# Full-height contraction for the row-maximum score matmuls, with the shift rows of the query stack zeroed by DMA from a DRAM block

A Trainium2 kernel in raw Bass, reviewed for correctness before it was run.

## The reference

~~~python
import numpy as np
import jax
import jax.numpy as jnp
def _softmax(x, axis=-1):
    return jax.nn.softmax(x, axis=axis)
def _gelu(x):
    return jax.nn.gelu(x, approximate=True)
def _silu(x):
    return jax.nn.silu(x)
def _sigmoid(x):
    return jax.nn.sigmoid(x)
def _layernorm(x, axis=-1, eps=1e-05):
    m = jnp.mean(x, axis=axis, keepdims=True)
    v = jnp.var(x, axis=axis, keepdims=True)
    return (x - m) / jnp.sqrt(v + eps)
def _scatter_add(tgt, idx, src, axis=0):
    return tgt.at[idx].add(src)
def _segment_sum(src, seg, n):
    return jax.ops.segment_sum(src, seg, n)
kernel_name = 'mk_xattn_seq_d1_seqx_r2_8ccbed'
def setup_inputs(seed: int=0):
    np.random.seed(seed)
    _w = jnp.asarray
    def _rec_inputs():
        import jax
        import jax.numpy as jnp
        _rk = jax.random.key(seed)
        x = -0.0002928 + 1 * jax.random.normal(jax.random.fold_in(_rk, 1), (32, 512, 512), jnp.float32)
        _lenS = 512 - jax.random.randint(jax.random.fold_in(_rk, 7), (32,), 0, max(1, 512 // 4) + 1, jnp.int32)
        _lenS2 = 512 - jax.random.randint(jax.random.fold_in(_rk, 8), (32,), 0, max(1, 512 // 4) + 1, jnp.int32)
        _ctx_1024P = jax.random.normal(jax.random.fold_in(_rk, 11), (32, 16, 512), jnp.float32)
        _ctx_1024c = jax.random.dirichlet(jax.random.fold_in(_rk, 511), 0.3 * jnp.ones((16,), jnp.float32), (32, 512))
        _ctx_1024t = jnp.einsum('bsk,bkd->bsd', _ctx_1024c, _ctx_1024P)
        _ctx_1024t = _ctx_1024t * jax.lax.rsqrt(jnp.mean(jnp.square(_ctx_1024t)) + 1e-12) * 0.953939
        ctx_1024 = 2.81802e-05 + 1.00001 * (_ctx_1024t + 0.3 * jax.random.normal(jax.random.fold_in(_rk, 611), (32, 512, 512), jnp.float32))
        return (x, ctx_1024)
    x, ctx_1024 = _rec_inputs()
    def _L0_xattn_setup():
        import jax, jax.numpy as jnp
        import numpy as np
        D_Q = 512
        D_KV = 512
        D_ATTN = 512
        NUM_HEADS = 16
        D_HEAD = D_ATTN // NUM_HEADS
        def layer_norm(x, gamma, beta, eps=1e-05):
            mu = jnp.mean(x, axis=-1, keepdims=True)
            var = jnp.var(x, axis=-1, keepdims=True)
            return (x - mu) * jax.lax.rsqrt(var + eps) * gamma + beta
        key = jax.random.key(seed)
        ks = jax.random.split(key, 10)
        B, N_q, N_kv = (4, 512, 2048)
        s_q = 1.0 / np.sqrt(D_Q)
        s_kv = 1.0 / np.sqrt(D_KV)
        s_a = 1.0 / np.sqrt(D_ATTN)
        return {'q': jax.random.normal(ks[0], (B, N_q, D_Q), jnp.float32), 'kv': jax.random.normal(ks[1], (B, N_kv, D_KV), jnp.float32), 'q_norm_g': jnp.ones((D_Q,), jnp.float32), 'q_norm_b': jnp.zeros((D_Q,), jnp.float32), 'kv_norm_g': jnp.ones((D_KV,), jnp.float32), 'kv_norm_b': jnp.zeros((D_KV,), jnp.float32), 'Wq': jax.random.normal(ks[2], (D_Q, D_ATTN), jnp.float32) * s_q, 'Wk': jax.random.normal(ks[3], (D_KV, D_ATTN), jnp.float32) * s_kv, 'Wv': jax.random.normal(ks[4], (D_KV, D_ATTN), jnp.float32) * s_kv, 'Wo': jax.random.normal(ks[5], (D_ATTN, D_Q), jnp.float32) * s_a, 'bo': jnp.zeros((D_Q,), jnp.float32)}
    _L0_xattn_all = _L0_xattn_setup()
    _L0_xattn_in = {k: v for k, v in _L0_xattn_all.items() if k in ('q_norm_g', 'q_norm_b', 'kv_norm_g', 'kv_norm_b', 'Wq', 'Wk', 'Wv', 'Wo', 'bo')}
    del _L0_xattn_all
    return {'x': x, 'ctx_1024': ctx_1024, 'L0_xattn_q_norm_g': _L0_xattn_in['q_norm_g'], 'L0_xattn_q_norm_b': _L0_xattn_in['q_norm_b'], 'L0_xattn_kv_norm_g': _L0_xattn_in['kv_norm_g'], 'L0_xattn_kv_norm_b': _L0_xattn_in['kv_norm_b'], 'L0_xattn_Wq': _L0_xattn_in['Wq'], 'L0_xattn_Wk': _L0_xattn_in['Wk'], 'L0_xattn_Wv': _L0_xattn_in['Wv'], 'L0_xattn_Wo': _L0_xattn_in['Wo'], 'L0_xattn_bo': _L0_xattn_in['bo']}
def reference(x, ctx_1024, L0_xattn_q_norm_g, L0_xattn_q_norm_b, L0_xattn_kv_norm_g, L0_xattn_kv_norm_b, L0_xattn_Wq, L0_xattn_Wk, L0_xattn_Wv, L0_xattn_Wo, L0_xattn_bo):
    import jax
    import jax.numpy as jnp
    def _L0_xattn_ref(q, kv, q_norm_g, q_norm_b, kv_norm_g, kv_norm_b, Wq, Wk, Wv, Wo, bo):
        import jax, jax.numpy as jnp
        import numpy as np
        D_Q = 512
        D_KV = 512
        D_ATTN = 512
        NUM_HEADS = 16
        D_HEAD = D_ATTN // NUM_HEADS
        def layer_norm(x, gamma, beta, eps=1e-05):
            mu = jnp.mean(x, axis=-1, keepdims=True)
            var = jnp.var(x, axis=-1, keepdims=True)
            return (x - mu) * jax.lax.rsqrt(var + eps) * gamma + beta
        B, N_q, _ = q.shape
        N_kv = kv.shape[1]
        qn = layer_norm(q, q_norm_g, q_norm_b)
        kvn = layer_norm(kv, kv_norm_g, kv_norm_b)
        Q = (qn @ Wq).reshape(B, N_q, NUM_HEADS, D_HEAD).transpose(0, 2, 1, 3)
        K = (kvn @ Wk).reshape(B, N_kv, NUM_HEADS, D_HEAD).transpose(0, 2, 1, 3)
        V = (kvn @ Wv).reshape(B, N_kv, NUM_HEADS, D_HEAD).transpose(0, 2, 1, 3)
        scores = jnp.einsum('bhqd,bhkd->bhqk', Q, K) / jnp.sqrt(jnp.float32(D_HEAD))
        attn = jax.nn.softmax(scores, axis=-1)
        ctx = jnp.einsum('bhqk,bhkd->bhqd', attn, V)
        ctx = ctx.transpose(0, 2, 1, 3).reshape(B, N_q, D_ATTN)
        out = q + jax.nn.gelu(ctx @ Wo + bo, approximate=False)
        return out
    x = _L0_xattn_ref(x, ctx_1024, L0_xattn_q_norm_g, L0_xattn_q_norm_b, L0_xattn_kv_norm_g, L0_xattn_kv_norm_b, L0_xattn_Wq, L0_xattn_Wk, L0_xattn_Wv, L0_xattn_Wo, L0_xattn_bo)
    return x
_drawn_inputs = setup_inputs
def setup_inputs(seed=0):
    import zlib
    import numpy as np
    out = dict(_drawn_inputs(seed))
    spreads = {'L0_xattn_q_norm_g': (1.0, 0.6),
     'L0_xattn_q_norm_b': (0.0, 0.76),
     'L0_xattn_kv_norm_g': (1.0, 0.2),
     'L0_xattn_kv_norm_b': (0.0, 0.1),
     'L0_xattn_bo': (0.0, 0.1)}
    factors = {}
    for name, (base, spread) in spreads.items():
        noise = np.random.default_rng([zlib.crc32(name.encode()), seed]).standard_normal(out[name].shape)
        drawn = base * np.exp(spread * noise) if base else spread * noise
        out[name] = jnp.asarray(drawn.astype(out[name].dtype))
    for name, factor in factors.items():
        out[name] = (out[name] * factor).astype(out[name].dtype)
    return out
~~~

## The kernel before

This version passed the check below.

Parts that the change does not touch are left out, as marked.

~~~python
from contextlib import ExitStack
import concourse.bass as bass
from concourse import mybir
ALU = mybir.AluOpType
ACT = mybir.ActivationFunctionType
AX_X = mybir.AxisListType.X
AX_XY = mybir.AxisListType.XY
F32 = mybir.dt.float32
F32R = mybir.dt.float32r
P = 128
D = 512
NC = D // P
HEADS = 16
DH = D // HEADS
NZ = D // DH
HU = P // DH
NU = HEADS // HU
KROWS = 3 * DH
SROW = KROWS
SHIFTS = P - SROW
SCALE = float(DH) ** -0.5
EPS = 1e-5
TERMS = ((0, 0), (0, 1), (1, 0))
PARTS = 6
CHUNKS = len(TERMS) * NC // PARTS
NGEN = 3
NSCORE = 4
OVER_BATCH = ("v", "o", "gelu", "res_add", "store", "res", "load", "ln", "la", "lv", "norm", "x", "first_res", "ob")
ORDER = {
# ... lines 30 to 56 left out
    ),
    "sp": (
        "load*8 rq rk store res",
        "rq rk store res store",
        "store first_res rk rq first_res",
        "rq rk",
    ),
}
# ... lines 65 to 86 left out
PLAN_OF_ALL = {engine: items(engine) for engine in ORDER}
PLAN = PLAN_OF_ALL
# ... lines 89 to 92 left out
PLAN_OF_HEAD = {engine: [sorted(step, key=head_rank) if s == 2 else sorted(step, key=head_rank_of_scores) if s == 3 else step
# ... lines 94 to 105 left out
            assert _n < NC or _kind != "v" or _i == _s and _j < _at
AFTER_ST = []
for _s in range(NU):
    _last = PLAN["pe"][_s].index(("st", NC - 1, HU - 1))
    AFTER_ST.append(next(_n for _kind, _n, _part in PLAN["pe"][_s][_last:] if _kind == "pv"))
SCORES = [[(_kind, HU * _n + _part) for _kind, _n, _part in PLAN["pe"][_s] if _kind in ("st", "s")] for _s in range(NU)]
SCORE_AT = {(_s, *_item): _i for _s in range(NU) for _i, _item in enumerate(SCORES[_s])}
PER_STEP = 2 * NC * HU
GEN = []
GEN_AT = {}
for _s in range(NU):
    for _kind, _n, _part in PLAN["pe"][_s]:
        if _part == 0 and _kind in ("v", "o", "x"):
            GEN_AT[(_kind, _n)] = len(GEN)
            GEN.append((_kind, {"v": _s // (NU - 1), "o": -1, "x": 1}[_kind], _n, 2 * NC if _kind == "x" else NC))
        if _part == 0 and _kind in ("q", "k", "m", "z"):
            _off = _s + {"q": 2, "k": 2, "m": 1, "z": -1}[_kind]
            GEN_AT[(_kind, _off % NU)] = len(GEN)
            GEN.append((_kind, _off // NU, _off % NU, NU))
def bank_before(i, count, banks):
    batch, at = divmod(i, count)
    return i - banks if at >= banks else batch * count - 1 - (count - 1 - at) % banks
def build(nc, x, ctx_in, q_g, q_b, kv_g, kv_b, wq, wk, wv, wo, bo, out):
    B = x.shape[0]
    with ExitStack() as es:
        def sb(name, shape, dt=F32):
            return es.enter_context(nc.sbuf_tensor(name, shape, dt))
        def ps(name):
            return es.enter_context(nc.psum_tensor(name, [P, D], F32))
        def sem(name):
            return es.enter_context(nc.semaphore(name))
        w_hl = {n: sb(f"w_{n}", [P, 2, NC, D], F32R) for n in "qkvo"}
        q_stack = sb("q_stack", [P, 2, HU, D], F32R)
        k_stack = sb("k_stack", [P, 2, HU, D], F32R)
        q_nat = sb("q_nat", [P, 2, D], F32R)
        k_nat = sb("k_nat", [P, 2, D], F32R)
        xt = {"x": sb("xT", [P, 2, NC, D], F32R), "c": sb("cT", [P, 2, NC, D], F32R)}
        v_sb = sb("v_sb", [P, NC, D])
        probs = sb("probs", [P, NC, HU, D])
        ctx_hl = sb("ctx_hl", [P, 2, NU, D], F32R)
        ctx_n = sb("ctx_n", [P, D])
        tok = sb("tok", [P, 2 * NC, D])
        res = sb("res", [P, 2, D])
        act_out = sb("act_out", [P, D])
        bias_all = sb("bias_all", [P, D])
        z_inv = sb("z_inv", [P, NZ])
        ident = sb("ident", [P, P])
        ones = sb("ones", [P, P])
        maxes = sb("maxes", [P, 2, P])
# ... lines 155 to 158 left out
        chunk_mask = sb("chunk_mask", [P, NC])
        head_mask = sb("head_mask", [P, HU])
        stats = sb("stats", [P, 8, 6])
        moments = sb("moments", [P, 8, 2])
# ... lines 163 to 167 left out
        minus_half = sb("minus_half", [P, 1])
        bias_q = sb("bias_q", [P, NU])
        bias_k = sb("bias_k", [P, NU])
        bias_v = sb("bias_v", [P, NU])
        norm_rows = sb("norm_rows", [4 * NC, P])
        norm_cols = sb("norm_cols", [P, 4, NC])
        score = [ps(f"score{i}") for i in range(NSCORE)]
        ctx_ps = ps("ctx")
        gen = [ps(f"gen{i}") for i in range(NGEN)]
        full = {k: sem(f"{k}_in_psum") for k in "vomzxqk"}
        free = {k: sem(f"{k}_out_of_psum") for k in "vomzxqk"}
        st_full = sem("st_full")
        s_full = sem("s_full")
        exp_done = sem("exp_done")
        max_done = sem("max_done")
        pv_done = sem("pv_done")
        q_hi = sem("q_hi")
        k_hi = sem("k_hi")
        x_hi = sem("x_hi")
        max_cut_done = sem("max_cut_done")
        max_copied = sem("max_copied")
        shift_rows = sem("shift_rows")
        mask_made = sem("mask_made")
        stack_used = sem("stack_used")
        q_stacked = sem("q_stacked")
        k_stacked = sem("k_stacked")
        pool_added = sem("pool_added")
        ctx_read = sem("ctx_read")
        ctx_hi = sem("ctx_hi")
        ctx_split = sem("ctx_split")
        res_loaded = [sem(f"res_loaded{i}") for i in range(2)]
        act_out_free = sem("act_out_free")
        stored = [sem(f"stored{i}") for i in range(2)]
        tile_loaded = [sem(f"tile_loaded{i}") for i in range(8)]
        ln_stats = sem("ln_stats")
        ln_aggr = sem("ln_aggr")
        ln_var = sem("ln_var")
        ln_rstd = sem("ln_rstd")
        ln_done = sem("ln_done")
        ln_shift = sem("ln_shift")
        z_inverted = sem("z_inverted")
        z_spread = sem("z_spread")
        consts = sem("consts")
        w_loaded = {n: sem(f"w_{n}_loaded") for n in "qkvo"}
        cols_loaded = sem("cols_loaded")
        bias_mm = sem("bias_mm")
        bias_row = sem("bias_row")
        bias_turned = sem("bias_turned")
        bias_cols = sem("bias_cols")
# ... lines 217 to 229 left out
        out_v = out.rearrange("b (i p) d -> (b i) p d", p=P)
        def known(b):
            return isinstance(b, int)
        def raw(ap):
            return ap.bitcast(F32)
        def valid(b):
            return not known(b) or 0 <= b < B
        def wait(eng, s, value):
            assert known(value) or value.min_val > 0
            if not known(value) or value > 0:
                eng.wait_ge(s, value)
        def last(b):
            return known(b) and b == B - 1
        def last_bank(n):
            if n < 2:
# ... lines 245 to 252 left out
        def gen_bank(eng, b, kind, n):
            back = bank_before(GEN_AT[(kind, n)], len(GEN), NGEN)
            while back > -3 * len(GEN):
                kind2, off, n2, per = GEN[back % len(GEN)]
                b2 = b + off + back // len(GEN)
                if valid(b2):
                    wait(eng, free[kind2], b2 * per + n2 + 1)
                    break
                back = bank_before(back, len(GEN), NGEN)
            return gen_at(kind, n)
        def score_at(s, kind, i):
            return score[(PER_STEP * s + SCORE_AT[(s, kind, i)]) % NSCORE]
        def score_bank(eng, b, s, kind, i):
            back = bank_before(PER_STEP * s + SCORE_AT[(s, kind, i)], PER_STEP * NU, NSCORE)
            while back > -2 * PER_STEP * NU:
                b2, s2 = b + back // (PER_STEP * NU), back % (PER_STEP * NU) // PER_STEP
                kind2, i2 = SCORES[s2][back % PER_STEP]
                b3, u3 = unit(b2, s2, 0 if kind2 == "st" else 1)
                if valid(b3):
                    wait(eng, exp_done if kind2 == "st" else max_done, 16 * (NU * b3 + u3) + i2 + 1)
                    break
                back = bank_before(back, PER_STEP * NU, NSCORE)
            return score_at(s, kind, i)
        def restack(eng, u, nat, stack, parts, done):
            for third, part in parts:
                eng.dma_start(raw(stack[DH * third:DH * (third + 1), u % 2, :, :]),
                              raw(nat[:, part, :])).then_inc(done, 16)
        def by_head(name, ap):
            return ap.rearrange("p (u j d) -> p u j d", j=HU, d=DH) if name in "qk" else ap
        def scaled(name, c):
            return v_sb[:, c, :] if name == "q" else tok[:, c, :]
        def by_dim(name, ap):
            return ap.rearrange("p (u d j) -> p u j d", j=HU, d=DH) if name in "qk" else ap
        def all_batches(eng, batch):
            batch(-1)
            batch(0)
            with eng.Fori(1, B - 1) as b:
                batch(b)
            batch(B - 1)
            batch(B)
        block = es.enter_context(nc.Block())
        @block.sync
        def _(sp):
            def prepare(b, s):
                if (b, s) == (-1, 1):
                    for n, (name, w) in enumerate((("q", wq), ("k", wk), ("v", wv), ("o", wo))):
                        sp.dma_start(probs[:, n], w.rearrange("(c p) n -> p c n", p=P)).then_inc(w_loaded[name], 16)
            def load_tile(b, i):
                if valid(b - 1):
                    wait(sp, full["x"], 8 * (b - 1) + i + 1)
                src = x_v[NC * b + i] if i < NC else c_v[NC * b + i - NC]
                sp.dma_start(tok[:, i, :], src).then_inc(tile_loaded[i], 16)
            def load_residual(b, i):
                if last(b):
                    wait(sp, full["x"], 8 * (B - 1) + i + 1)
                    sp.dma_start(tok[:, i, :], x_v[NC * b + i]).then_inc(tile_loaded[i], 16)
                    return
                wait(sp, stored[i % 2], 16 * (2 * b + i // 2))
                sp.dma_start(res[:, i % 2, :], x_v[NC * b + i]).then_inc(res_loaded[i % 2], 16)
            def batch(b):
                PLAN = plan_of(b)
                for s in range(NU):
                    if known(b):
                        prepare(b, s)
                    b1, u1 = unit(b, s, 1)
                    b2, u2 = unit(b, s, 2)
                    for kind, n, part in PLAN["sp"][s]:
                        if kind == "load" and valid(b + 1):
                            load_tile(b + 1, n)
                        if kind in ("rq", "rk") and valid(b2) and not (kind == "rq" and known(b) and (b, s) == (-1, 2)):
                            which = kind[1]
                            wait(sp, free[which], NU * b2 + u2 + 1)
                            wait(sp, stack_used, NU * b2 + u2 + 1)
                            if which == "q":
                                restack(sp, u2, q_nat, q_stack, ((0, 0), (1, 0), (2, 1)), q_stacked)
                            else:
                                restack(sp, u2, k_nat, k_stack, ((0, 0), (1, 1), (2, 0)), k_stacked)
                        if kind == "res" and valid(b - 1) and not last(b - 1):
                            load_residual(b - 1, 2 + n)
                        if kind == "first_res" and valid(b):
                            load_residual(b, n)
                            if last(b):
                                load_residual(b, n + 2)
                        if kind == "store" and valid(b - 1):
                            wait(sp, act_out_free, 4 * (b - 1) + n + 2)
                            src = tok[:, n, :] if last(b - 1) else res[:, n % 2, :]
                            sp.dma_start(out_v[NC * (b - 1) + n], src).then_inc(stored[n % 2], 16)
            all_batches(sp, batch)
            for i in range(2):
                sp.wait_ge(stored[i], 16 * 2 * B)
        @block.gpsimd
        def _(pool):
            pool.memset(ident[:], 0.0).then_inc(consts, 1)
            pool.memset(ones[:], 1.0).then_inc(consts, 1)
            pool.memset(minus_half[:], -0.5).then_inc(consts, 1)
            pool.memset(low_row[:], 0.0).then_inc(consts, 1)
            pool.memset(cut_sign[:], 1.0).then_inc(consts, 1)
            pool.memset(act_out[:], 0.0).then_inc(act_out_free, 1)
            pool.wait_ge(consts, 5)
            pool.affine_select(out=ident[:], in_=ident[:], compare_op=ALU.not_equal, fill=1.0, base=0,
                               pattern=[[-1, P]], channel_multiplier=1).then_inc(consts, 1)
            pool.wait_ge(consts, 6)
            pool.affine_select(out=cut_sign[:], in_=cut_sign[:], compare_op=ALU.is_ge, fill=-1.0,
                               base=SROW + SHIFTS // 2 - 1, pattern=[[0, 1]], channel_multiplier=-1).then_inc(consts, 1)
            pool.wait_ge(consts, 7)
            pool.affine_select(out=low_row[:], in_=low_row[:], compare_op=ALU.is_ge, fill=1.0,
                               base=SROW + SHIFTS // 2 - 1, pattern=[[0, 1]], channel_multiplier=-1).then_inc(consts, 1)
            def prepare(b, s):
                if (b, s) == (-1, 2):
# ... lines 362 to 371 left out
            def add(t, n):
                c, half = n // 2, n % 2
                heads = slice(HU // 2 * half, HU // 2 * (half + 1))
                wait(pool, exp_done, 16 * t + HU * (c + 1) + 2 * (half + 1))
                wait(pool, pv_done, 4 * t + c + 2)
                if c > 0:
# ... lines 378 to 380 left out
            def batch(b):
                PLAN = plan_of(b)
                for s in range(NU):
                    if known(b):
                        prepare(b, s)
                    bp, up = unit(b, s, -1)
                    for kind, n, part in PLAN["pool"][s]:
# ... lines 388 to 398 left out
                        if kind == "res_add" and valid(b - 1) and not last(b - 1):
                            wait(pool, free["o"], 4 * (b - 1) + n + 1)
                            wait(pool, res_loaded[n % 2], 16 * (2 * (b - 1) + n // 2 + 1))
                            pool.tensor_tensor(res[:, n % 2], res[:, n % 2], act_out[:], ALU.add).then_inc(act_out_free, 1)
                        if kind == "split" and valid(bp):
                            wait(pool, ctx_hi, NU * bp + up + 1)
                            pool.tensor_tensor(ctx_hl[:, 1, up], ctx_n[:], raw(ctx_hl[:, 0, up]),
                                               ALU.subtract).then_inc(ctx_split, 1)
            all_batches(pool, batch)
        @block.scalar
        def _(act):
# ... lines 410 to 442 left out
            def batch(b):
                PLAN = plan_of(b)
                for s in range(NU):
                    t = NU * b + s
                    b1, u1 = unit(b, s, 1)
                    b2, u2 = unit(b, s, 2)
                    bp, up = unit(b, s, -1)
                    for kind, n, part in PLAN["act"][s]:
                        if kind in ("q", "k") and known(b) and kind == first_of(PLAN, "act", s):
                            prepare(b, s)
                        if kind == "st" and valid(b):
                            if n < 3 and part % 2 == 0:
                                wait(act, pool_added, 6 * (t - 1) + 2 * n + part // 2 + 1)
                            if n == 3 and part == 0:
                                wait(act, full["z"], t)
                            i = HU * n + part
                            wait(act, st_full, 16 * t + i + 1)
                            act.activation(probs[:, n, part, :], score_at(s, "st", i)[:], ACT.Exp,
# ... lines 461 to 465 left out
                            act.activation(ctx_hl[:, 0, up, :], ctx_n[:], ACT.Identity).then_inc(ctx_hi, 1)
                        bv = b + (s == NU - 1)
                        if kind == "v" and valid(bv):
                            wait(act, full["v"], 4 * bv + n + 1)
                            wait(act, pv_done, 16 * (bv - 1) + 12 + n + 1)
                            act.activation(v_sb[:, n, :], gen_at("v", n)[:], ACT.Identity).then_inc(free["v"], 1)
                        if kind == "gelu" and valid(b - 1):
                            wait(act, o_biased, 4 * (b - 1) + n + 1)
                            if not last(b - 1):
                                wait(act, act_out_free, 4 * (b - 1) + n + 1)
                            dst = v_sb[:, n, :] if last(b - 1) else act_out[:]
                            act.activation(dst, o_bank(b - 1, n)[:], ACT.Gelu).then_inc(free["o"], 1)
                        if kind == "norm" and valid(b + 1):
                            tile = tok[:, n, :]
                            wait(act, ln_shift, 8 * (b + 1) + n + 1)
                            act.activation(tile, tile, ACT.Identity, bias=neg_shift[:, n:n + 1],
                                           scale=rstd[:, n:n + 1]).then_inc(ln_done, 1)
                        if kind == "x" and valid(b + 1):
                            wait(act, full["x"], 8 * (b + 1) + n + 1)
                            act.activation(xt["x" if n < NC else "c"][:, 0, :, P * (n % NC):P * (n % NC + 1)],
                                           gen_at("x", n)[:].rearrange("p (c n) -> p c n", c=NC),
                                           ACT.Identity).then_inc(x_hi, 1)
                        if kind == "q" and valid(b2):
                            wait(act, full["q"], NU * b2 + u2 + 1)
                            wait(act, q_stacked, 48 * (NU * b2 + u2))
                            act.activation(q_nat[:, 0, :], gen_at("q", u2)[:], ACT.Identity,
                                           bias=bias_q[:, u2:u2 + 1]).then_inc(q_hi, 1)
                            if known(b) and (b, s) == (-1, 2):
                                act.wait_ge(q_hi, 1)
                                act.wait_ge(stack_used, 1)
                                restack(act, u2, q_nat, q_stack, ((0, 0), (1, 0)), q_stacked)
                                act.wait_ge(free["q"], 1)
                                act.dma_start(raw(q_stack[2 * DH:3 * DH, u2 % 2, :, :]),
                                              raw(q_nat[:, 1, :])).then_inc(q_stacked, 16)
                        if kind == "k" and valid(b2):
                            wait(act, full["k"], NU * b2 + u2 + 1)
                            wait(act, k_stacked, 48 * (NU * b2 + u2))
                            if known(b) and (b, s) == (-1, 2):
                                act.wait_ge(bias_cols, 2)
                            act.activation(k_nat[:, 0, :], gen_at("k", u2)[:], ACT.Identity,
                                           bias=bias_k[:, u2:u2 + 1]).then_inc(k_hi, 1)
                        if kind == "mh" and valid(b1):
                            wait(act, full["m"], NU * b1 + u1 + 1)
                            wait(act, free["m"], NU * b1 + u1)
                            act.activation(max_cut[SROW:P, :], gen_at("m", u1)[SROW:P, 0:P], ACT.Identity,
                                           scale=cut_sign[SROW:P, 0:1]).then_inc(max_cut_done, 1)
                        if kind == "mx" and valid(b1):
                            wait(act, free["m"], NU * b1 + u1 + 1)
                            act.activation(q_stack[SROW:P, u1 % 2, :, P * n:P * (n + 1)],
                                           raw(max_hl[SROW:P, :]).unsqueeze(1).to_broadcast([SHIFTS, HU, P]),
                                           ACT.Identity, scale=chunk_mask[SROW:P, n:n + 1]).then_inc(shift_rows, 1)
            all_batches(act, batch)
        @block.vector
        def _(dve):
            dve.memset(maxes[:], 0.0)
            dve.memset(z_inv[:], 1.0).then_inc(stack_used, 2)
            dve.wait_ge(consts, 8)
            dve.tensor_reduce(chunk_mask[:], ident[:].rearrange("p (g c) -> p c g", c=NC), AX_X,
                              ALU.add).then_inc(mask_made, 1)
            dve.tensor_reduce(head_mask[:], ident[:].rearrange("p (g h c) -> p h g c", h=HU, c=NC), AX_XY,
                              ALU.add).then_inc(mask_made, 1)
            dve.wait_ge(cols_mm, 1)
            dve.tensor_copy(norm_cols[:], score[3][:, 0:4 * NC].rearrange("p (n c) -> p n c", c=NC)).then_inc(cols_ready, 1)
            def low_weights(n, name, gain):
                for c in range(NC):
                    dve.wait_ge(w_hi, NC * n + c + 1)
                    dst, high = w_hl[name][:, 1, c, :], raw(w_hl[name][:, 0, c, :])
                    if name in "qk":
                        dve.tensor_tensor(dst, scaled(name, c), high, ALU.subtract).then_inc(w_ready, 1)
# ... lines 535 to 539 left out
            def bias_row_out(n):
                dve.wait_ge(bias_mm, n + 1)
                dve.tensor_copy(res[0:1, n, :].rearrange("p (u d j) -> p u j d", j=HU, d=DH),
                                score[n][0:1, :].rearrange("p (u j d) -> p u j d", j=HU, d=DH)).then_inc(bias_row, 1)
            def heads_of_stack(slot):
                dve.tensor_copy(k_stack[SROW:P, slot, :, :],
                                head_mask[SROW:P, :].unsqueeze(2).to_broadcast([SHIFTS, HU, D])).then_inc(mask_made, 1)
            def bias_column_out(n, dst):
                dve.wait_ge(bias_turned, n + 1)
# ... lines 549 to 570 left out
            def low_part(dst, psum, hi, done, bias=None):
                if bias is None:
                    dve.tensor_tensor(dst, psum, raw(hi), ALU.subtract).then_inc(done, 1)
                else:
                    dve.scalar_tensor_tensor(out=dst, in0=psum, scalar=bias, in1=raw(hi), op0=ALU.add,
                                             op1=ALU.subtract).then_inc(done, 1)
            def batch(b):
                PLAN = plan_of(b)
                for s in range(NU):
                    b1, u1 = unit(b, s, 1)
                    b2, u2 = unit(b, s, 2)
                    bp, up = unit(b, s, -1)
                    t1, t2, tp = NU * b1 + u1, NU * b2 + u2, NU * bp + up
                    for kind, n, part in PLAN["dve"][s]:
                        if kind in ("q", "k") and known(b) and kind == first_of(PLAN, "dve", s):
                            prepare(b, s)
                        if kind == "s" and valid(b1):
                            i = NC * n + part
                            if i == 0:
                                wait(dve, full["m"], t1 - 1)
                            wait(dve, s_full, 16 * t1 + i + 1)
                            dve.tensor_reduce(maxes[:, u1 % 2, SROW + i:SROW + i + 1], score_at(s, "s", i)[:], AX_X, ALU.max,
                                              negate=True).then_inc(max_done, 1)
                        if kind == "zt" and valid(bp):
                            wait(dve, full["z"], tp + 1)
# ... lines 596 to 630 left out
                        if kind == "ob" and valid(b - 1):
# ... lines 632 to 634 left out
                            for i in range(max(n - 1, 0), NC if n == NC - 1 else n):
                                if last(b - 1):
                                    wait(dve, free["o"], 4 * (b - 1) + i + 1)
                                    wait(dve, tile_loaded[i], 16 * (B + 1))
                                    dve.tensor_tensor(tok[:, i, :], tok[:, i, :], v_sb[:, i, :],
                                                      ALU.add).then_inc(act_out_free, 1)
                        if kind == "q" and valid(b2):
                            wait(dve, q_hi, t2 + 1)
# ... lines 643 to 648 left out
                        if kind == "md" and valid(b1):
                            wait(dve, max_done, 16 * (t1 + 1))
                            dve.tensor_reduce(maxes[:, u1 % 2, SROW + SHIFTS // 2:P],
                                              maxes[:, u1 % 2, SROW:SROW + SHIFTS // 2].unsqueeze(2), AX_X,
                                              ALU.max).then_inc(max_copied, 1)
                        if kind == "ml" and valid(b1):
                            wait(dve, max_cut_done, t1 + 1)
                            wait(dve, shift_rows, NC * t1)
                            dve.scalar_tensor_tensor(out=max_hl[SROW:P, :], in0=gen_at("m", u1)[SROW:P, 0:P],
                                                     scalar=low_row[SROW:P, 0:1], in1=raw(max_cut[SROW:P, :]),
# ... lines 659 to 661 left out
        def _(pe):
            pe.wait_ge(consts, 8)
            pe.wait_ge(cols_loaded, 16 * 4)
            pe.matmul(score[3][:, 0:4 * NC], norm_rows[:], ident[0:4 * NC, 0:4 * NC], start=True, stop=True,
                      is_transpose=True).then_inc(cols_mm, 1)
            def bias_row_chunk(n, name, shift, c):
                if c == 0:
# ... lines 669 to 673 left out
            def bias_column(n):
                pe.wait_ge(bias_row, n + 1)
                for u in range(NU):
                    mm = pe.matmul(score[2 + n][:, u:u + 1], res[0:1, n, P * u:P * (u + 1)],
                                   ones[0:1, 0:1], start=True, stop=True)
                mm.then_inc(bias_turned, 1)
            def prepare(kind, b, s):
# ... lines 681 to 696 left out
                if (kind, b, s) == ("v", -1, 3):
# ... lines 698 to 700 left out
                    for u in range(NU):
                        pe.matmul(ctx_ps[:, :], bias_v[:, u:u + 1].to_broadcast([P, P]), probs[:, 3, u, :],
                                  start=(u == 0), stop=False)
                    pe.matmul(ctx_ps[:, :], ones[0:1, :], bias_all[0:1, :], start=False, stop=True).then_inc(bo_mm, 1)
                if kind == "v" and b + s // (NU - 1) == 0:
                    pe.wait_ge(w_ready, 12)
# ... lines 707 to 719 left out
            def row_sums(bank, chunks):
                for i, c in enumerate(chunks):
                    for j in range(HU):
                        mm = pe.matmul(bank[DH * j:DH * (j + 1), :], ones[:, 0:DH], probs[:, c, j, :], start=(i == 0),
                                       stop=(i == len(chunks) - 1))
# ... lines 725 to 728 left out
                    mm = pe.matmul(bank[:, :], stationary(hs, c), moving(hm, c), start=(i == 0),
                                   stop=(i == len(TERMS) * NC - 1))
                return mm
            def batch(b):
                PLAN = plan_of(b)
                for s in range(NU):
                    b1, u1 = unit(b, s, 1)
                    b2, u2 = unit(b, s, 2)
                    bp, up = unit(b, s, -1)
                    t, t1, t2, tp = NU * b + s, NU * b1 + u1, NU * b2 + u2, NU * bp + up
                    for kind, n, part in PLAN["pe"][s]:
                        if kind in ("q", "k") and part == 0 and known(b) and kind == first_of(PLAN, "pe", s):
                            prepare("q", b, s)
                        if kind in ("v", "st", "k") and (n, part) == (0, 0) and known(b):
                            prepare(kind, b, s)
                        if kind == "st" and valid(b):
                            i = HU * n + part
                            if i == 0:
                                wait(pe, shift_rows, NC * (t + 1))
                            pe.matmul(score_bank(pe, b, s, "st", i)[:, :], k_stack[:, s % 2, part, P * n:P * (n + 1)],
                                      q_stack[:, s % 2, part, :], start=True, stop=True).then_inc(st_full, 1)
                        if kind == "s" and valid(b1):
                            i = NC * n + part
                            if i == 0:
                                wait(pe, q_stacked, 48 * (t1 + 1))
                                wait(pe, k_stacked, 48 * (t1 + 1))
                            pe.matmul(score_bank(pe, b, s, "s", i)[:, :], q_stack[0:KROWS, u1 % 2, n, P * part:P * (part + 1)],
                                      k_stack[0:KROWS, u1 % 2, n, :], start=True, stop=True).then_inc(s_full, 1)
                        if (kind, n) == ("pv", 0) and last(b) and s == NU - 1:
                            wait(pe, ctx_split, NU * B - 2)
                            for kind2, count in (("z", NU * B - 1), ("m", NU * B), ("q", NU * B), ("k", NU * B),
                                                 ("x", 2 * NC * B), ("v", NC * B), ("o", NC * (B - 1))):
                                wait(pe, free[kind2], count)
                            last_products((0, 1), (0, 1))
                        if (kind, n) == ("pv", 1) and last(b) and s == NU - 1:
                            wait(pe, exp_done, 16 * NU * B)
                            row_sums(gen_at("z", NU - 1), range(NC))
                        if kind == "pv" and valid(b):
                            wait(pe, exp_done, 16 * t + 8 * n + 8)
                            if n == 0:
                                wait(pe, ctx_read, t)
                            if s == 0:
                                wait(pe, free["v"], 4 * b + 2 * n + 2)
                            for c in (2 * n, 2 * n + 1):
                                for j in range(HU):
                                    lo = P * s + DH * j
                                    mm = pe.matmul(ctx_ps[DH * j:DH * (j + 1), :], v_sb[:, c, lo:lo + DH],
                                                   probs[:, c, j, :], start=(c == 0), stop=(c == NC - 1))
                                    if n == AFTER_ST[s] and c % 2 == 0 and j == 0:
                                        mm.then_inc(stack_used, 1)
                                mm.then_inc(pv_done, 1)
                        if kind == "z" and valid(bp):
# ... lines 781 to 810 left out
                        if kind == "x" and valid(b + 1):
                            bank = gen_bank(pe, b, "x", n)
                            wait(pe, ln_done, 8 * (b + 1) + n + 1)
                            for c in range(NC):
                                mm = pe.matmul(bank[:, P * c:P * (c + 1)],
                                               tok[:, n, P * c:P * (c + 1)], ident[:], start=True,
                                               stop=True, is_transpose=True)
                            mm.then_inc(full["x"], 1)
                            if known(b) and b == -1 and n >= NC:
                                if n == NC:
                                    pe.wait_ge(cols_ready, 1)
                                bias_row_chunk(0, "q", 1, n - NC)
                        if kind in ("q", "k") and valid(b2):
                            bank = gen_bank(pe, b, kind, u2) if part == 0 else gen_at(kind, u2)
                            if part == 0 and u2 == 0:
                                wait(pe, free["x"], 8 * b2 + (NC if kind == "q" else 2 * NC))
                            src = xt["x" if kind == "q" else "c"]
                            if known(b) and (b, s) == (-1, 2) and CHUNKS * part == 2 * NC:
                                pe.wait_ge(w_ready, NC if kind == "q" else 2 * NC)
                            mm = product(bank, lambda h, c: w_hl[kind][:, h, c, P * u2:P * (u2 + 1)],
                                         lambda h, c: src[:, h, c, :], part)
                            if part == PARTS - 1:
                                mm.then_inc(full[kind], 1)
                        if kind == "m" and valid(b1):
                            bank = gen_bank(pe, b, "m", u1)
                            wait(pe, max_copied, t1 + 1)
                            pe.matmul(bank[:, 0:P],
                                      maxes[:, u1 % 2, :], ident[:], start=True, stop=True,
                                      is_transpose=True).then_inc(full["m"], 1)
            all_batches(pe, batch)
_INS = ["x", "ctx_1024", "L0_xattn_q_norm_g", "L0_xattn_q_norm_b", "L0_xattn_kv_norm_g", "L0_xattn_kv_norm_b",
        "L0_xattn_Wq", "L0_xattn_Wk", "L0_xattn_Wv", "L0_xattn_Wo", "L0_xattn_bo"]
def kernel(**inputs):
# ... lines 844 to 848 left out
    for name in _INS:
        a = np.ascontiguousarray(inputs[name])
        arrays[f"in_{name}"] = a
        args.append(nc.dram_tensor(f"in_{name}", a.shape, mybir.dt.from_np(a.dtype), kind="ExternalInput").ap())
    shape = arrays["in_x"].shape
    args.append(nc.dram_tensor("out_0", shape, F32, kind="ExternalOutput").ap())
# ... lines 855 to 858 left out
~~~

## The change

The score matmuls that feed the row maxima now contract over all 128 partitions of `q_stack` and `k_stack` instead of the first 96. For the extra 32 rows to add nothing, each unit's shift rows in `q_stack` are first filled with zeros from a small DRAM tensor, which is written once from the cleared `act_out`. The zero fill is counted on `q_stacked` with the three restack copies, so a unit is ready at 64 instead of 48. The shift rows are written later as before, for the transposed scores.

~~~diff
--- before.py
+++ after.py
@@ -126,8 +126,9 @@
     batch, at = divmod(i, count)
     return i - banks if at >= banks else batch * count - 1 - (count - 1 - at) % banks
 def build(nc, x, ctx_in, q_g, q_b, kv_g, kv_b, wq, wk, wv, wo, bo, out):
     B = x.shape[0]
+    zero_rows = nc.dram_tensor("zero_rows", (SHIFTS, HU * D), F32).ap()
     with ExitStack() as es:
         def sb(name, shape, dt=F32):
             return es.enter_context(nc.sbuf_tensor(name, shape, dt))
         def ps(name):
@@ -188,8 +189,9 @@
         max_copied = sem("max_copied")
         shift_rows = sem("shift_rows")
         mask_made = sem("mask_made")
         stack_used = sem("stack_used")
+        zeros_stored = sem("zeros_stored")
         q_stacked = sem("q_stacked")
         k_stacked = sem("k_stacked")
         pool_added = sem("pool_added")
         ctx_read = sem("ctx_read")
@@ -294,8 +296,10 @@
         @block.sync
         def _(sp):
             def prepare(b, s):
                 if (b, s) == (-1, 1):
+                    sp.wait_ge(act_out_free, 1)
+                    sp.dma_start(zero_rows.rearrange("r (c n) -> (r c) n", n=D), act_out[:]).then_inc(zeros_stored, 16)
                     for n, (name, w) in enumerate((("q", wq), ("k", wk), ("v", wv), ("o", wo))):
                         sp.dma_start(probs[:, n], w.rearrange("(c p) n -> p c n", p=P)).then_inc(w_loaded[name], 16)
             def load_tile(b, i):
                 if valid(b - 1):
@@ -318,15 +322,21 @@
                     b2, u2 = unit(b, s, 2)
                     for kind, n, part in PLAN["sp"][s]:
                         if kind == "load" and valid(b + 1):
                             load_tile(b + 1, n)
+                        if kind == "rq" and valid(b2):
+                            if known(b) and (b, s) == (-1, 2):
+                                sp.wait_ge(zeros_stored, 16)
+                            wait(sp, stack_used, NU * b2 + u2 + 1)
+                            sp.dma_start(raw(q_stack[SROW:P, u2 % 2, :, :]),
+                                         zero_rows.rearrange("r (c n) -> r c n", n=D)).then_inc(q_stacked, 16)
                         if kind in ("rq", "rk") and valid(b2) and not (kind == "rq" and known(b) and (b, s) == (-1, 2)):
                             which = kind[1]
                             wait(sp, free[which], NU * b2 + u2 + 1)
-                            wait(sp, stack_used, NU * b2 + u2 + 1)
                             if which == "q":
                                 restack(sp, u2, q_nat, q_stack, ((0, 0), (1, 0), (2, 1)), q_stacked)
                             else:
+                                wait(sp, stack_used, NU * b2 + u2 + 1)
                                 restack(sp, u2, k_nat, k_stack, ((0, 0), (1, 1), (2, 0)), k_stacked)
                         if kind == "res" and valid(b - 1) and not last(b - 1):
                             load_residual(b - 1, 2 + n)
                         if kind == "first_res" and valid(b):
@@ -486,9 +496,9 @@
                                            gen_at("x", n)[:].rearrange("p (c n) -> p c n", c=NC),
                                            ACT.Identity).then_inc(x_hi, 1)
                         if kind == "q" and valid(b2):
                             wait(act, full["q"], NU * b2 + u2 + 1)
-                            wait(act, q_stacked, 48 * (NU * b2 + u2))
+                            wait(act, q_stacked, 64 * (NU * b2 + u2))
                             act.activation(q_nat[:, 0, :], gen_at("q", u2)[:], ACT.Identity,
                                            bias=bias_q[:, u2:u2 + 1]).then_inc(q_hi, 1)
                             if known(b) and (b, s) == (-1, 2):
                                 act.wait_ge(q_hi, 1)
@@ -749,12 +759,12 @@
                                       q_stack[:, s % 2, part, :], start=True, stop=True).then_inc(st_full, 1)
                         if kind == "s" and valid(b1):
                             i = NC * n + part
                             if i == 0:
-                                wait(pe, q_stacked, 48 * (t1 + 1))
+                                wait(pe, q_stacked, 64 * (t1 + 1))
                                 wait(pe, k_stacked, 48 * (t1 + 1))
-                            pe.matmul(score_bank(pe, b, s, "s", i)[:, :], q_stack[0:KROWS, u1 % 2, n, P * part:P * (part + 1)],
-                                      k_stack[0:KROWS, u1 % 2, n, :], start=True, stop=True).then_inc(s_full, 1)
+                            pe.matmul(score_bank(pe, b, s, "s", i)[:, :], q_stack[:, u1 % 2, n, P * part:P * (part + 1)],
+                                      k_stack[:, u1 % 2, n, :], start=True, stop=True).then_inc(s_full, 1)
                         if (kind, n) == ("pv", 0) and last(b) and s == NU - 1:
                             wait(pe, ctx_split, NU * B - 2)
                             for kind2, count in (("z", NU * B - 1), ("m", NU * B), ("q", NU * B), ("k", NU * B),
                                                  ("x", 2 * NC * B), ("v", NC * B), ("o", NC * (B - 1))):
~~~

## The check

The check is the build for the chip, then a run in the instruction-level simulator with its race detector on. The run must end, and the outputs must be finite and agree with the reference within bounds. The ways it can end:

A. it passes
B. a data race: two accesses to the same memory (SBUF, PSUM or DRAM) that nothing orders, a PSUM bank conflict among them
C. a semaphore race: a wait that different increments can meet, or an increment or clear that is not ordered with a wait and can change what the wait sees
D. deadlock or hang: instructions wait on each other for ever, whether the build finds the cycle, the simulator stops, or the run times out
E. NaN or inf turns up in an output or on the way
F. wrong values: finite, but they differ from the reference by more than the check allows
G. a read of memory that was never written or still holds another tile's data, or an access out of bounds
H. the build refuses the kernel: no space, an operand or instruction that the hardware rules do not allow, or a check of the builder such as low-precision accumulation
I. the chip stops the program with an error

## The review, before the run

**Shapes and dtypes.** `zero_rows` is (32, 2048). It is written as (128, 512) from `act_out` and read as (32, 4, 512) into `q_stack[SROW:P, slot]`, so the shapes match. Both sides are F32 views, as in `restack`, so no DMA casts.

**Source of the zeros.** Pool's memset of `act_out` increments `act_out_free`. SP waits for 1 before the store, and waits for `zeros_stored` 16 before the first fill. The first Gelu that overwrites `act_out` lies far downstream of those waits. Safe.

**Reuse of the shift rows.** The fill for unit t waits for `stack_used >= t+1`. The counter starts at 2, so for t >= 2 this means the `st` matmuls of unit t-2 have finished with the slot. `mx` waits for `free["m"]`, which follows `max_copied`, all 16 `max_done` and all 16 `s_full`. So `mx` cannot overwrite the zeros before the `s` matmuls have read them. Safe.

**Numerics.** The added terms are zero times a 0/1 head mask, so the sums do not change, provided both sides are initialised.

**Mask rows of `k_stack`.** Unit 0's `s` matmuls run at (b, s) = (-1, 3) and now read `k_stack[SROW:P, 0]`. `heads_of_stack` on DVE writes those rows. The visible `s` branch has no wait on `mask_made`. Order exists if that write precedes, in DVE program order, the low parts that release the restacks. That code is hidden, so a smaller risk remains.

**Counts on `q_stacked`.** The totals agree: 16 + 3×16 = 64 per unit, matching PE's `64 * (t1 + 1)` and ACT's `64 * (NU * b2 + u2)`. What remains is which increments can make up each total.

Before the change, restacks of unit t+1 needed `free["q"]` for t+1. That needed ACT's write of `q_nat`, which waited for every restack of unit t. No increment of the next unit could therefore appear before the current unit was complete. The new fill does not touch `q_nat` and is issued before the wait on `free["q"]`. Apart from `zeros_stored` before the first fill, its own gate is only `stack_used`.

For t >= 2 that gate probably suffices. `stack_used >= t+1` comes from PE after the last `st` of step t-2. If the first `s` of that step comes earlier in PE order, PE has already passed `q_stacked >= 64*t`.

For units 0 and 1 the gate is open from the start, because `dve.memset(z_inv[:], 1.0).then_inc(stack_used, 2)` grants both:

- At (-1, 2), SP issues fill 0, while ACT issues unit 0's three restacks on its own queue. The third is issued only after `free["q"]` reaches 1.
- At (-1, 3), the listed order is `rq rk`. SP sees `stack_used >= 2` already true and issues fill 1 at once, also onto `q_stacked`. The `rk` waits of unit 0 concern `free["k"]` and do not wait for any q restack to complete.

Up to 80 increments can then be outstanding while PE waits for 64 before unit 0's `s` matmuls. ACT waits for the same 64 before overwriting `q_nat` for unit 1. Fill 0 + fill 1 + two restacks also make 64, with the third restack still in flight. Partial counts from five DMAs can also add up to 64.

PE could then read `q_stack[64:96, 0]` before the low part lands, and ACT could overwrite `q_nat` under a DMA that still reads it. Issue order closes nothing: the Trainium skill's page "DMA: Bandwidth & Descriptors" says DMA completion is not FIFO and asks for one semaphore per in-flight slot.

The head plan's sort is hidden, but it would need an unusual order to put fill 1 behind a completed unit 0.

**Deadlock.** SP's new waits depend only on Pool's memset, its own store and the same `stack_used` values as before. No cycle appears.

The place that deserves the least trust is the zero fill's `.then_inc(q_stacked, 16)` for unit 1, set against the waits for 64. A detector that looks at memory first could report the same fault as a data race.

Chances: A 0.14, B 0.14, C 0.62, D 0.01, E 0.02, F 0.01, G 0.05, H 0.01, I 0.00.

Forecast: C.

## The result

The version failed with a semaphore race.

~~~text
SemaphoreRace: PE (I-3575) waits for semaphore $128 q_stacked >= 64, which can be met by Activation (I-1081) (incremented it to 16), Activation (I-1082) (incremented it to 32), Activation (I-1084) (incremented it to 48), SP (I-73) (incremented it to 64) and also by Activation (I-1082) (incremented it to 32), Activation (I-1084) (incremented it to 48), SP (I-73) (incremented it to 64), SP (I-75) (incremented it to 80): on hardware the wait may pass after either.
~~~

## The repair

A later version passed the same check. Against the failing version:

~~~diff
--- before.py
+++ after.py
@@ -185,18 +185,19 @@
         q_hi = sem("q_hi")
         k_hi = sem("k_hi")
         x_hi = sem("x_hi")
         max_cut_done = sem("max_cut_done")
         max_copied = sem("max_copied")
         shift_rows = sem("shift_rows")
         mask_made = sem("mask_made")
         stack_used = sem("stack_used")
         zeros_stored = sem("zeros_stored")
+        rows_cleared = [sem(f"rows_cleared{i}") for i in range(2)]
         q_stacked = sem("q_stacked")
         k_stacked = sem("k_stacked")
         pool_added = sem("pool_added")
         ctx_read = sem("ctx_read")
         ctx_hi = sem("ctx_hi")
         ctx_split = sem("ctx_split")
         res_loaded = [sem(f"res_loaded{i}") for i in range(2)]
         act_out_free = sem("act_out_free")
         stored = [sem(f"stored{i}") for i in range(2)]
@@ -322,19 +323,19 @@
                     b2, u2 = unit(b, s, 2)
                     for kind, n, part in PLAN["sp"][s]:
                         if kind == "load" and valid(b + 1):
                             load_tile(b + 1, n)
                         if kind == "rq" and valid(b2):
                             if known(b) and (b, s) == (-1, 2):
                                 sp.wait_ge(zeros_stored, 16)
                             wait(sp, stack_used, NU * b2 + u2 + 1)
                             sp.dma_start(raw(q_stack[SROW:P, u2 % 2, :, :]),
-                                         zero_rows.rearrange("r (c n) -> r c n", n=D)).then_inc(q_stacked, 16)
+                                         zero_rows.rearrange("r (c n) -> r c n", n=D)).then_inc(rows_cleared[u2 % 2], 16)
                         if kind in ("rq", "rk") and valid(b2) and not (kind == "rq" and known(b) and (b, s) == (-1, 2)):
                             which = kind[1]
                             wait(sp, free[which], NU * b2 + u2 + 1)
                             if which == "q":
                                 restack(sp, u2, q_nat, q_stack, ((0, 0), (1, 0), (2, 1)), q_stacked)
                             else:
                                 wait(sp, stack_used, NU * b2 + u2 + 1)
                                 restack(sp, u2, k_nat, k_stack, ((0, 0), (1, 1), (2, 0)), k_stacked)
                         if kind == "res" and valid(b - 1) and not last(b - 1):
@@ -491,19 +492,19 @@
                             act.activation(tile, tile, ACT.Identity, bias=neg_shift[:, n:n + 1],
                                            scale=rstd[:, n:n + 1]).then_inc(ln_done, 1)
                         if kind == "x" and valid(b + 1):
                             wait(act, full["x"], 8 * (b + 1) + n + 1)
                             act.activation(xt["x" if n < NC else "c"][:, 0, :, P * (n % NC):P * (n % NC + 1)],
                                            gen_at("x", n)[:].rearrange("p (c n) -> p c n", c=NC),
                                            ACT.Identity).then_inc(x_hi, 1)
                         if kind == "q" and valid(b2):
                             wait(act, full["q"], NU * b2 + u2 + 1)
-                            wait(act, q_stacked, 64 * (NU * b2 + u2))
+                            wait(act, q_stacked, 48 * (NU * b2 + u2))
                             act.activation(q_nat[:, 0, :], gen_at("q", u2)[:], ACT.Identity,
                                            bias=bias_q[:, u2:u2 + 1]).then_inc(q_hi, 1)
                             if known(b) and (b, s) == (-1, 2):
                                 act.wait_ge(q_hi, 1)
                                 act.wait_ge(stack_used, 1)
                                 restack(act, u2, q_nat, q_stack, ((0, 0), (1, 0)), q_stacked)
                                 act.wait_ge(free["q"], 1)
                                 act.dma_start(raw(q_stack[2 * DH:3 * DH, u2 % 2, :, :]),
                                               raw(q_nat[:, 1, :])).then_inc(q_stacked, 16)
@@ -754,19 +755,20 @@
                         if kind == "st" and valid(b):
                             i = HU * n + part
                             if i == 0:
                                 wait(pe, shift_rows, NC * (t + 1))
                             pe.matmul(score_bank(pe, b, s, "st", i)[:, :], k_stack[:, s % 2, part, P * n:P * (n + 1)],
                                       q_stack[:, s % 2, part, :], start=True, stop=True).then_inc(st_full, 1)
                         if kind == "s" and valid(b1):
                             i = NC * n + part
                             if i == 0:
-                                wait(pe, q_stacked, 64 * (t1 + 1))
+                                wait(pe, q_stacked, 48 * (t1 + 1))
+                                wait(pe, rows_cleared[u1 % 2], 16 * (NU // 2 * b1 + u1 // 2 + 1))
                                 wait(pe, k_stacked, 48 * (t1 + 1))
                             pe.matmul(score_bank(pe, b, s, "s", i)[:, :], q_stack[:, u1 % 2, n, P * part:P * (part + 1)],
                                       k_stack[:, u1 % 2, n, :], start=True, stop=True).then_inc(s_full, 1)
                         if (kind, n) == ("pv", 0) and last(b) and s == NU - 1:
                             wait(pe, ctx_split, NU * B - 2)
                             for kind2, count in (("z", NU * B - 1), ("m", NU * B), ("q", NU * B), ("k", NU * B),
                                                  ("x", 2 * NC * B), ("v", NC * B), ("o", NC * (B - 1))):
                                 wait(pe, free[kind2], count)
                             last_products((0, 1), (0, 1))
~~~

## Which parts matter

Each of these was run through the same check:

- only the part of the repair at lines 194 to 194 (from `q_stacked = sem("q_stacked")`) of the failing version: failed with a semaphore race, as before
- only the part of the repair at lines 500 to 500 (from `wait(act, q_stacked, 64 * (NU * b2 + u2))`) of the failing version: failed with a semaphore race, as before
- the repair without its part at lines 331 to 331 (from `zero_rows.rearrange("r (c n) -> r c n", n=D)).then_inc(q_stacked, 16)`) of the failing version: failed with a semaphore race ("SemaphoreRace: Activation (I-1103) waits for semaphore $130 q_stacked >= 48, which can be met by Activation (I-1081) (incremented it to 16), Activation (I-1082) (incremented it to 32), Activation (I-1084) (incremented it to 48) and also by Activation (I-1084) (incremented it to 48), SP (I-73) (incremented it to 64), SP (I-75) (incremented it to 80): on hardware the wait may pass after either.")
- the repair without its part at lines 500 to 500 (from `wait(act, q_stacked, 64 * (NU * b2 + u2))`) of the failing version: deadlocked ("DeadlockException: Deadlock detected! / simulate(): machine quiescent with 60 timeline(s) still parked — deadlock: /   core 0 I-1103: parked on SemWait { wait: SyncWait { sync_type: semaphore, id: 130, ant_name: Some("q_stacked"), wait_mode: sem_ge_imm, wait_value: Some(64), wait_reg: None }, receive_overhead_ns: 8 }")
- the repair without its part at lines 763 to 763 (from `wait(pe, q_stacked, 64 * (t1 + 1))`) of the failing version: failed with a semaphore race, as before

## Why

**The fault.** The change puts a second kind of increment on a semaphore whose waits only bound a total. The shift-row fill ends in `.then_inc(q_stacked, 16)`. The waits became `wait(pe, q_stacked, 64 * (t1 + 1))` and `wait(act, q_stacked, 64 * (NU * b2 + u2))`. The total per unit is right, 16 + 3 × 16 = 64. However, apart from `zeros_stored` for unit 0, the fill's own gate is only `wait(sp, stack_used, NU * b2 + u2 + 1)`, and it is issued before SP's wait on `free["q"]`.

**Order of events.** The PE wait for 64 has `t1 = 0`, so it belongs to unit 0. Unit 0's three restacks come from ACT: two from `restack(act, u2, q_nat, q_stack, ((0, 0), (1, 0)), q_stacked)`, then a wait on `free["q"]`, then a third DMA. That matches I-1081, I-1082 and I-1084.

SP's first two increments of `q_stacked` in code order are fill 0 and fill 1. In the run they brought the count to 64 and 80, so I-73 is fill 0 and I-75 is fill 1. Fill 1 needs `stack_used >= 2`, which `dve.memset(z_inv[:], 1.0).then_inc(stack_used, 2)` grants at the start. The numbers leave room for one instruction between the fills, which fits that single wait.

Five increments of 16 can therefore be outstanding while PE waits for 64. In the run three restacks and fill 0 brought the count to 64. The tool's other set is I-1082, I-1084, I-73 and I-75, which leaves out I-1081, the copy into `q_stack` rows 0 to 31.

Before the change this could not happen. A q restack of unit t+1 needs `free["q"]`, which follows ACT's write of `q_nat`, which follows all 48 counts of unit t.

**What removes it.** The fill now increments `rows_cleared[u2 % 2]`, and both `q_stacked` waits return to 48 per unit, so the old argument holds again. PE also waits for `16 * (NU // 2 * b1 + u1 // 2 + 1)`. NU is 4, so each slot gets two fills per batch and that count is exact.

The next fill on the same semaphore is for unit t+2. Its `stack_used` gate follows unit t's `st` matmuls, which come after PE's wait. This is a cure: by this reading each of these waits can now be met by only one set of increments, and the version passed. By the same reading, one shared `rows_cleared` would still mix fills 0 and 1 (not run).

**What the partial runs decide.**
- The declaration alone and ACT's 48 alone each fail as before.
- Without the moved increment, the tool reports ACT's wait for 48, which can be met by three restacks or by I-1084 and the two fills.
- Without ACT's 48, ACT parks on 64. Unit 0 now brings only 48, and more needs ACT to go on.
- Without PE's part, the result is again a semaphore race. PE's 64 then needs unit 0's 48 plus any one of unit 1's three restacks; that reading comes from the code, as the message is not printed.

So the moved increment, ACT's count and PE's part (its count and its new wait, taken together) are needed together. The declaration only supplies the name.

**Not settled.** No run separates PE's new `rows_cleared` wait from its 48. Keeping one semaphore and issuing the fill after SP's `free["q"]` wait might also work (not run). The failing run names only PE's wait, so ACT's wait for 64 was not shown to be ambiguous, though the same five increments reach it.

## On a chip

It could do harm on a chip, depending on timing: the Trainium skill's page "DMA: Bandwidth & Descriptors" says two DMAs in flight on one semaphore can let a wait pass before the earlier data has landed. PE could then read rows of `q_stack` that a restack had not yet written. No run on a chip is shown.

## The review in hindsight

The review was right, and the step that decided it was: "SP sees `stack_used >= 2` already true and issues fill 1 at once, also onto `q_stacked`." From there it counted 80 outstanding against a wait for 64 and named fill 0, fill 1 and two restacks as a second way to meet it. That is the shape of the set the tool printed.

One detail differs. The review continued "PE could then read `q_stack[64:96, 0]` before the low part lands", while the tool's set leaves out I-1081, the first restack. Nothing printed excludes the low part as well.

The worry about the mask rows of `k_stack` did not bear out. The repaired version still reads `k_stack[:, u1 % 2, n, :]` with no added wait on `mask_made`, and it passed.

## What to carry to other kernels

When a new DMA is added to a semaphore that already counts others, matching the total is not enough. List every increment that can be outstanding when each wait is reached, including the next trip's, and ask whether a different subset, partial counts of a DMA included, reaches the same count. Look first at the earliest trips, where a gate that starts with credit, here `stack_used` at 2, lets two trips through at once. If the new DMA has a different gate from the others, give it its own semaphore, one per buffer slot, make the reader wait on that semaphore too, and return the old waits to their old counts. Then check that the slot's next fill cannot be issued before that wait has passed.
